# A change to a kernel

A Trainium2 kernel in raw Bass. Each change is traced through the code before it is run; then its result is given, and at the end why.

## The inputs

The reference program's inputs, by name, type and shape:

~~~text
x: float32 [8, 256, 128]
ctx_768: float32 [8, 256, 96]
L0_xattn_W_Q: float32 [128, 128]
L0_xattn_W_K: float32 [96, 128]
L0_xattn_W_V: float32 [96, 128]
L0_xattn_W_O: float32 [128, 128]
L0_xattn_ln_lat_g: float32 [128]
L0_xattn_ln_lat_b: float32 [128]
L0_xattn_ln_in_g: float32 [96]
L0_xattn_ln_in_b: float32 [96]
L0_ffn_W_r: float32 [128, 128]
L0_ffn_W_k: float32 [128, 128]
L0_ffn_W_v: float32 [128, 128]
L0_ffn_mu_r: float32 [128]
L0_ffn_mu_k: float32 [128]
L1_xattn_Wq: float32 [128, 128]
L1_xattn_bq: float32 [128]
L1_xattn_Wk: float32 [96, 128]
L1_xattn_bk: float32 [128]
L1_xattn_Wv: float32 [96, 128]
L1_xattn_bv: float32 [128]
L1_xattn_W1: float32 [128, 256]
L1_xattn_b1: float32 [256]
L1_xattn_W2: float32 [256, 128]
L1_xattn_b2: float32 [128]
L1_ffn_router_w: float32 [8, 128]
L1_ffn_w_gate: float32 [8, 256, 128]
L1_ffn_w_up: float32 [8, 256, 128]
L1_ffn_w_down: float32 [8, 128, 256]
L2_xattn_Wq: float32 [128, 128]
L2_xattn_bq: float32 [128]
L2_xattn_Wk: float32 [96, 128]
L2_xattn_bk: float32 [128]
L2_xattn_Wv: float32 [96, 128]
L2_xattn_bv: float32 [128]
L2_xattn_Wo: float32 [128, 128]
L2_xattn_bo: float32 [128]
L2_ffn_ln_g: float32 [128]
L2_ffn_ln_b: float32 [128]
L2_ffn_rW: float32 [128, 8]
L2_ffn_rb: float32 [8]
L2_ffn_W1: float32 [8, 128, 256]
L2_ffn_b1: float32 [8, 256]
L2_ffn_W2: float32 [8, 256, 128]
L2_ffn_b2: float32 [8, 128]
L3_xattn_ln1_g: float32 [128]
L3_xattn_ln1_b: float32 [128]
L3_xattn_ln2_g: float32 [96]
L3_xattn_ln2_b: float32 [96]
L3_xattn_Wq: float32 [128, 128]
L3_xattn_bq: float32 [128]
L3_xattn_Wk: float32 [96, 128]
L3_xattn_bk: float32 [128]
L3_xattn_Wv: float32 [96, 128]
L3_xattn_bv: float32 [128]
L3_xattn_Wo: float32 [128, 128]
L3_xattn_bo: float32 [128]
L3_ffn_gate_w: float32 [8, 128]
L3_ffn_w1: float32 [8, 128, 128]
L3_ffn_w2: float32 [8, 128, 128]
L3_ffn_w3: float32 [8, 128, 128]
L3_ffn_w1s: float32 [1, 128, 128]
L3_ffn_w2s: float32 [1, 128, 128]
L3_ffn_w3s: float32 [1, 128, 128]
~~~

## The kernel

This version passes the check below. Parts that the changes do not touch are left out, as marked.

~~~python
from contextlib import ExitStack
import math
import concourse.bass as bass
from concourse import mybir
import numpy as np
F32 = mybir.dt.float32
BF16 = mybir.dt.bfloat16
I32 = mybir.dt.int32
ALU = mybir.AluOpType
ACT = mybir.ActivationFunctionType
AX = mybir.AxisListType.X
P = 128
B = 8
T = 256
D = 128
C = 96
NT = B * T // P
EPS = 1e-5
NBLK = 4
BLK = B * T // NBLK
BT = BLK // P
E = 8
# ... lines 23 to 46 left out
ATT = ("att0", "att1", "att2")
# ... lines 48 to 50 left out
MOE = ("moe1", "moe2", "moe3")
SORTED = ("moe1", "moe2")
EXPERT = {"moe1": 768, "moe2": 512, "moe3": 384}
# ... lines 54 to 60 stand in the diff
def part_tiles(g):
    return E + (2 * P * len(PART[g]) - E) // P
# ... lines 63 to 91 left out
LATE_STEPS = {4: 2, 6: 3}
# ... lines 93 to 95 left out
TAKEN_OUT = -1e30
# ... lines 97 to 104 left out
RING = 8
# ... lines 106 to 124 left out
ALL_ATT = {s: (1, 8) for s in (*ATT, "att3")}
AT_ONCE = ("moe1", "moe2", "att3", "moe3")
GROUPS = {"moe1": PART, "moe2": PART, "att3": tuple(range(t, t + BT) for t in range(0, NT, BT)),
          "moe3": (range(0, BT), range(BT, 3 * BT), range(3 * BT, NT))}
# ... lines 129 to 144 stand in the diff
EVENTS = {
    "stats_taken": {**PER_BATCH, **NORM_GROUPS},
    "moments_ready": {**PER_BATCH, **NORM_GROUPS},
    "var_ready": {**PER_BATCH, **NORM_GROUPS},
    "rstd_ready": {**PER_BATCH, **NORM_GROUPS},
    "z_ready": {**PER_BATCH, **{s: (4, 1) for s in AT_ONCE}, **CHUNKED},
# ... lines 151 to 157 stand in the diff
    "qk_ready": ALL_ATT,
    "v_ready": ALL_ATT,
# ... lines 160 to 214 left out
    "picked": SORTED_PARTS,
# ... lines 216 to 221 stand in the diff
    "mid_y": PER_MID,
# ... lines 223 to 249 left out
def build(nc, args, out):
    counts = Counts()
    done = counts.done
    with ExitStack() as ctx:
        def sb(name, shape, dt=F32):
            return ctx.enter_context(nc.sbuf_tensor(name, shape, dt))
        sem = {name: ctx.enter_context(nc.semaphore(name)) for name in EVENTS}
# ... lines 257 to 266 left out
        stored = ctx.enter_context(nc.semaphore("stored"))
# ... lines 268 to 273 left out
        x_sb = sb("x_sb", [P, NT, D])
# ... lines 275 to 293 left out
        stats = sb("stats", [P, NT, 6])
# ... lines 295 to 310 left out
        exps = sb("exps", [P, RING, 2 * T])
# ... lines 312 to 325 left out
        ht = sb("ht", [P, 2, 2, BLK])
        late = stack[0][:, :, :, :].rearrange("p h a t -> p (h a t)").bitcast(F32).rearrange("p (n t) -> p n t", t=BLK)
# ... lines 328 to 342 left out
        share = sb("share", [P, 2, NT])
# ... lines 344 to 359 left out
        mix_rstd = sb("mix_rstd", [P, 2])
# ... lines 361 to 367 stand in the diff
        mid_hid = exps[:, 7, 2 * P:4 * P].rearrange("p (n d) -> p n d", d=P)
# ... lines 369 to 376 left out
        ps = ctx.enter_context(nc.psum_tensor("ps", [P, 8, 512], F32))
        TURN, SIDE = 4, 7
# ... lines 379 to 435 left out
        def chain(link):
            def beats(s):
                k = CHAIN_BEATS[H[s]][CHAIN.index(link)]
                return [] if k is None else [region_beats(s)[-1] + k - H[s]]
            return beats
# ... lines 441 to 445 left out
        def logits_at(s, tiles):
            if s in SORTED:
                first = GROUPS[s][0 if tiles[0] in GROUPS[s][0] else 1][0]
                bank, at = (SIDE, 0) if first else (TURN, 2 * T - len(GROUPS[s][0]) * E if s == "moe1" else 0)
                return ps[:, bank, at + (tiles[0] - first) * E:at + (tiles[-1] + 1 - first) * E]
            bank = SIDE if s == "moe3" or tiles[0] in GROUPS[s][1] else 5
            return ps[:, bank, tiles[0] * E:(tiles[-1] + 1) * E]
        def turn_bank(s, i):
# ... lines 454 to 461 stand in the diff
            return 2 + 2 * (p % 2)
        def turn_event(s, i):
            return 2 * i if s == "att3" else i
        def context_event(i):
# ... lines 466 to 471 stand in the diff
            n = B * ATT.index(s) + b - back
# ... lines 473 to 475 left out
        def wait(eng, name, stage, b, k=None):
            value = done(name, stage, b, k)
            if isinstance(value, int) and value <= 0:
                return
            eng.wait_ge(sem[name], value)
        def before(stage):
            names = [s for s in STAGES if s != "ffn0"]
            return names[names.index(stage) - 1] if names.index(stage) else None
        def after(stage):
            return STAGES[STAGES.index(stage) + 1]
        def wait_x(eng, stage):
            prev = before(stage)
            if prev:
                eng.wait_ge(sem["x_updated"], done("x_updated", prev, 99))
        def uses(s, b):
            return [st for st in ATT for i in range(B)
                    if home(st, i)[0] == home(s, b)[0] and (ATT.index(st), i) <= (ATT.index(s), b)]
        def stack_total(s, b):
# ... lines 494 to 500 stand in the diff
        def part_of(j):
# ... lines 502 to 561 left out
        def _(sp):
# ... lines 563 to 655 left out
                    pass_tiles("moe1")
# ... lines 657 to 671 left out
            pass_tiles("moe2")
            wait(sp, "y_psum", "moe2", 0)
            sp.dma_start(pack["moe3"][:, 0:cols["moe3"]], args["moe3"]).then_inc(loaded["moe3"], 16)
            def spread(i):
                blk = SPREAD[i]
                at = slice(blk * BLK, (blk + 1) * BLK)
                wait(sp, "wt_ready", "moe3", 0, i)
                sp.dma_start(scratch[:, at], wt[:, at]).then_inc(wt_out, 16)
                sp.wait_ge(wt_out, 16 * (i + 1))
            def load_scale(m):
                blk, e = UNITS[SCALED[m]]
# ... lines 683 to 695 stand in the diff
                sp.dma_start(mid_rows[:, j % AHEAD, :], gathered[1][j * P:(j + 1) * P, :]).then_inc(taken_in[j % AHEAD], 16)
# ... lines 697 to 703 left out
            spread(1)
# ... lines 705 to 711 stand in the diff
                load_rows(j)
# ... lines 713 to 719 left out
            for j in range(MID_TILES - MID_STORED, MID_TILES):
# ... lines 721 to 730 stand in the diff
            dve.memset(zt[:, :, 0:1], 0.0).then_inc(const_ready, 1)
# ... lines 732 to 752 left out
                last.then_inc(sem["stats_taken"], 1)
# ... lines 754 to 769 left out
                last.then_inc(sem["z_ready"], 1)
            def stats_all(s, g, tiles):
                if before(s) in SORTED:
                    wait(dve, "joined", before(s), 0, tiles[-1])
                elif tiles[-1] == NT - 1:
                    wait_x(dve, s)
                else:
                    wait(dve, "x_updated", before(s), tiles[-1] // 2)
                wait(dve, "rstd_ready", before(s), 99)
# ... lines 779 to 782 left out
                last.then_inc(sem["stats_taken"], 1)
                moments_all(s, g, tiles)
# ... lines 785 to 791 stand in the diff
                    last = dve.bn_aggr(moments[:, t, :], stats[:, t, :])
                last.then_inc(sem["moments_ready"], 1)
            def apply_all(s, g, tiles):
# ... lines 795 to 801 stand in the diff
                    last = dve.tensor_scalar(z[:, t, :], x_sb[:, t, :], moments[:, t, 0:1], rstd[:, 0, t:t + 1],
                                             ALU.subtract, ALU.mult)
                    if t in [chunk[-1] for chunk in chunks_of(s)]:
                        last.then_inc(sem["z_ready"], 1)
            def keep_of_norm(s):
                r1 = rstd[:, 1, :]
                dve.tensor_scalar(keep[:, 0, :], r1, 1.0, None, ALU.add).then_inc(sem["x_plus"], 1)
# ... lines 809 to 831 left out
                    .then_inc(sem["x_updated"], 1)
# ... lines 833 to 940 left out
            def single_head():
# ... lines 942 to 949 left out
                def take_sum(m):
                    wait(dve, "p_ready", s, m)
                    dve.reciprocal(rden3[:, m % 2, :], den3[:, m % 2, :]).then_inc(sem["rden_ready"], 1)
                def average(d):
                    wait(dve, "rden_ready", s, d)
                    wait(dve, "pv_psum", s, d)
                    wait(dve, "ot_psum", s, d - 1)
                    for t in range(2):
                        last = dve.tensor_scalar(o[:, t, :], ps[:, 1, T + t * D:T + (t + 1) * D], rden3[:, d % 2, t:t + 1], None,
                                                 ALU.mult)
                    last.then_inc(sem["o_ready"], 1)
                def add_output(n):
                    wait(dve, "proj_psum", s, n)
                    wait(dve, "xb_ready", s, n)
                    dve.tensor_tensor(x_sb[:, 2 * n:2 * n + 2, :], ps[:, 5, 2 * D:4 * D].rearrange("p (t c) -> p t c", t=2),
                                      xb3[n % 2][:, :, :], ALU.add).then_inc(sem["x_updated"], 1)
                def keep_values(p):
# ... lines 967 to 969 left out
                    dve.tensor_tensor(v2[:, p % 3, :, :], ps[:, 1, 0:2 * D].rearrange("p (t c) -> p t c", t=2), bv,
                                      ALU.add).then_inc(sem["v_ready"], 1)
                def finish_older(step):
                    d, n = step - 2, step - 3
                    if valid(n):
                        add_output(n)
# ... lines 976 to 994 stand in the diff
                        finish_older(step)
# ... lines 996 to 999 left out
                        stats_all(s, i, GROUPS[s][i])
# ... lines 1001 to 1024 stand in the diff
                n = len(GROUPS[s][g])
                def chain(ins):
                    k = steps_taken.get(s, 0)
                    ins.then_inc(sem["route_steps"], 1)
                    wait(dve, "route_steps", s, 0, k)
                    steps_taken[s] = k + 1
                def over(a):
                    return a.unsqueeze(2).to_broadcast([P, n, E])
                return (chain, over, index8.unsqueeze(1).to_broadcast([P, n, E]), lg[:, ts, :],
                        [r[:, ts, :] for r in rt], [r[:, ts] for r in rs], weights[:, ts, :])
            def route_logits(s, g):
                chain, over, idx, lgg, rtg, rsg, wg = router_of(s, g)
                lp = logits_at(s, GROUPS[s][g]).rearrange("p (n e) -> p n e", e=E)
                wait(dve, "logits_psum", s, 0, g)
                if s == "moe2":
                    rb = par(s, "rb").unsqueeze(1).to_broadcast([P, len(GROUPS[s][g]), E])
                    chain(dve.tensor_tensor(lgg, lp, rb, ALU.add))
                else:
                    chain(dve.tensor_copy(lgg, lp))
                chain(dve.tensor_reduce(rsg[0], lgg, AX, ALU.max))
                dve.tensor_tensor(rtg[0], lgg, over(rsg[0]), ALU.subtract).then_inc(sem["route_exp_in"], 1)
            def pick_by_logit(s, g, thirds=range(3)):
                chain, over, idx, lgg, rtg, rsg, wg = router_of(s, g)
                if 0 in thirds:
                    wait(dve, "route_exp_in", s, 0, g)
                    chain(dve.scalar_tensor_tensor(out=rtg[1], in0=rtg[0], scalar=0.0, in1=idx, op0=ALU.is_equal, op1=ALU.mult))
# ... lines 1051 to 1059 stand in the diff
                    chain(dve.tensor_tensor(rtg[1], over(rsg[2]), idx, ALU.is_equal))
            def take_shares(s, g):
                chain, over, idx, lgg, rtg, rsg, wg = router_of(s, g)
                ts = slice(GROUPS[s][g][0], GROUPS[s][g][-1] + 1)
                wait(dve, "route_exp", s, 0, g)
# ... lines 1065 to 1095 stand in the diff
                    wait(dve, "ranks_psum", s, 0, g - 1)
                n = len(GROUPS[s][g])
                dve.tensor_copy(picks[:, 0, 0:n, :], rtg[2])
                dve.tensor_tensor(picks16[:, 0:n, :], rtg[2], rtg[1], ALU.add).then_inc(sem["picked"], 1)
                chain(dve.tensor_copy(picks[:, 1, 0:n, :], rtg[1]))
            def place_tokens(s, g, part):
                chain, over, idx, e_all, rtg, rsg, wg = router_of(s, g)
                tiles, at = GROUPS[s][g], lists_of(s)
                n, ts = len(tiles), slice(tiles[0], tiles[-1] + 1)
                ranks, picked = ranks_at(s, g), picks[:, :, 0:n, :]
# ... lines 1106 to 1125 left out
                    dve.tensor_copy(placed[:, :, ts], place[:, :, 0:n]).then_inc(sem["placed_ready"], 1)
# ... lines 1127 to 1150 left out
                last.then_inc(sem["joined"], 1)
# ... lines 1152 to 1194 left out
            def sorted_tiles(s):
                down_bias = load_down_bias(s, 0) if s == "moe2" else None
                for j in range(-2, ALL_TILES + 2):
# ... lines 1198 to 1212 left out
                    if 0 <= j - 2:
# ... lines 1214 to 1219 left out
                        else:
                            b2 = par(s, "b2")[:, bass.ds(down_bias, D)]
                            dve.tensor_tensor(y_kept[:, i, :], ps[:, 3 + j % 2, 0:D], b2, ALU.add).then_inc(sem["y_ready"], 1)
                            down_bias = load_down_bias(s, j - 1) if j - 1 < ALL_TILES else None
                    if j <= ALL_TILES:
                        beside_later_tile(s, j)
# ... lines 1226 to 1248 stand in the diff
                wait(dve, "y_psum", s, 0, n - 2)
                dve.tensor_tensor(ht[:, n % 2, 0, :], ps[:, 2 * (n % 2) + 1, :], gated[:, n % 2, :], ALU.mult)\
                    .then_inc(sem["h_ready"], 1)
            def scale_input(n):
                s, m = "moe3", SCALED.index(n)
                blk = UNITS[n][0]
                dve.wait_ge(scale_in[m % 2], 16 * (m // 2 + 1))
                wait(dve, "up_psum", s, 0, SCALED[m - 2]) if m >= 2 else None
                dve.tensor_tensor(zs[:, m % 2, :].rearrange("p (b t) -> p b t", b=2),
                                  zt[:, 2 * blk:2 * blk + 2, 1:1 + T],
# ... lines 1259 to 1268 stand in the diff
                if 0 <= j + 2 < MID_TILES:
# ... lines 1270 to 1282 left out
            def join_rows(t):
                for k in range(2):
                    n, landed = mid_fetch(t, k)
                    dve.wait_ge(back_in[n], landed)
                    last = dve.tensor_tensor(x_sb[:, t, :], back[:, n, :], x_sb[:, t, :], ALU.add)
                    if k == 0:
                        router_of("moe3", 1)[0](last)
                last.then_inc(sem["joined"], 1)
            def last_layer():
                dve.wait_ge(loaded["moe3"], whole("moe3"))
                for n in range(len(UNITS) + 1):
                    if n:
                        mul_h(n - 1)
# ... lines 1296 to 1309 stand in the diff
                    stats_all(s, len(NORMED[s]) - 1, NORMED[s][-1])
# ... lines 1311 to 1326 left out
        def _(pool):
# ... lines 1328 to 1334 stand in the diff
                ts = slice(tiles[0], tiles[-1] + 1)
# ... lines 1336 to 1358 left out
            def add_bias(s, d):
                wait(pool, "mixed", "ffn0", 99) if s == "att1" and d == B - 1 else None
                wait(pool, "x_updated", s, d - (2 if s == "att3" else 1))
                wait(pool, "joined", before(s), 0, 2 * d + 1) if before(s) in SORTED else None
                bo = par(s, "bo").unsqueeze(1).to_broadcast([P, 2, D])
                to = xb3[d % 2] if s == "att3" else xb
                pool.tensor_tensor(to[:, :, :], x_sb[:, 2 * d:2 * d + 2, :], bo, ALU.add).then_inc(sem["xb_ready"], 1)
# ... lines 1366 to 1509 left out
            for s in STAGES:
# ... lines 1511 to 1518 left out
                if s == "att3":
                    make_rstd_all(s, 1, GROUPS[s][1])
                    for t in range(2 * FETCHED_EARLY, NT):
# ... lines 1522 to 1527 left out
                        if t == 13:
                            make_rstd_all(s, 2, GROUPS[s][2])
# ... lines 1530 to 1545 stand in the diff
                    for t in MID:
# ... lines 1547 to 1549 left out
        def _(act):
            act.wait_ge(const_ready, 2)
            def copy_turned(s, p):
                wait(act, "zt_psum", s, p)
                wait(act, "qk_psum", s, p - 1)
# ... lines 1555 to 1562 left out
                last.then_inc(sem["zt_ready"], 1)
            def copy_all(s, chunks=range(4)):
                if chunks[0] == 0:
# ... lines 1566 to 1572 stand in the diff
                    if s in ("moe2", "att3"):
# ... lines 1574 to 1576 left out
                    last.then_inc(sem["zt_ready"], 1)
# ... lines 1578 to 1700 left out
            def route_exp(s, g):
                ts = slice(GROUPS[s][g][0], GROUPS[s][g][-1] + 1)
                if s in SORTED:
                    wait(act, "picked", s, 0, g)
                    nc.scalar.activation(rs[3][:, ts], rs[1][:, ts], ACT.Exp).then_inc(sem["route_exp"], 1)
                    return
                wait(act, "route_exp_in", s, 0, g)
                nc.scalar.activation(lg[:, ts, :], rt[0][:, ts, :], ACT.Exp).then_inc(sem["route_exp"], 1)
            def copy_weights(s, i):
                wait(act, "wt_psum", s, 0, SPREAD.index(i))
                nc.scalar.activation(wt[:, i * BLK:(i + 1) * BLK], ps[0:E, wt_bank(s, i), :], ACT.Copy)\
                    .then_inc(sem["wt_ready"], 1)
            def scale_rows(t):
                for k in range(2):
                    nc.scalar.activation(scaled[:, 2 * (t - MID[0]) + k, :], z[:, t, :], ACT.Copy, scale=share[:, k, t:t + 1])\
# ... lines 1716 to 1732 stand in the diff
                if n == 9:
                    copy_weights(s, SPREAD[1])
            def copy_context(i):
                s = "att3"
                wait(act, "zt_psum", s, 0, context_event(i))
                nc.scalar.activation(ctxt_sb[:, 2 * i * T:2 * (i + 1) * T], ps[0:C, 7, :],
                                     ACT.Identity, bias=par(s, "cb", C), scale=par(s, "cg", C))\
                    .then_inc(sem["zt_ready"], 1)
            def single_head():
                s = "att3"
                scale = float(D) ** -0.5
                def copy_pt(d):
                    wait(act, "pt_psum", s, d)
                    wait(act, "pv_psum", s, d - 1)
                    nc.scalar.activation(pt[:, :], ps[:, 3, :], ACT.Copy).then_inc(sem["pt_ready"], 1)
                def take_exp(m):
# ... lines 1749 to 1758 left out
                def copy_ot(n):
                    wait(act, "ot_psum", s, n)
                    wait(act, "proj_psum", s, n - 1)
                    nc.scalar.activation(ot[:, :], ps[:, 5, 0:T], ACT.Copy).then_inc(sem["ot_ready"], 1)
                def copy_older(step):
                    d, n = step - 2, step - 3
                    if valid(n):
                        copy_ot(n)
                    if valid(d):
                        copy_pt(d)
# ... lines 1769 to 1777 left out
                for step in range(B):
                    if step in LATE_STEPS:
                        copy_older(step)
                        take_exp(step - 1)
# ... lines 1782 to 1801 stand in the diff
                if e == 2:
# ... lines 1803 to 1913 left out
        def _(pe):
            pe.wait_ge(const_ready, 5)
            def turn(s, p):
                wait(pe, "z_ready", s, p)
# ... lines 1918 to 1922 left out
                last.then_inc(sem["zt_psum"], 1)
            def turn_all(s, chunks=range(4)):
                for i in chunks:
                    wait(pe, "z_ready", s, 0, i)
# ... lines 1927 to 1936 stand in the diff
                        wait(pe, "zt_ready", s, 0, turn_event(s, i - 1))
                    for k, t in enumerate(chunks_of(s)[i]):
                        last = pe.transpose(ps[:, turn_bank(s, i), k * P:(k + 1) * P], z[:, t, :], ident)
                    last.then_inc(sem["zt_psum"], 1)
            def logits(s, g, tiles=None):
# ... lines 1942 to 1948 stand in the diff
                if tiles[-1] == GROUPS[s][g][-1]:
# ... lines 1950 to 1969 stand in the diff
            def turn_o(s, d, bank):
# ... lines 1971 to 2076 left out
                        .then_inc(sem["qk_psum"], 1)
# ... lines 2078 to 2194 left out
                last.then_inc(sem["zt_psum"], 1)
            def single_head():
                s = "att3"
                def turn_probs(d):
                    wait(pe, "p_ready", s, d)
                    wait(pe, "pt_ready", s, d - 1)
                    for kt in range(2):
                        for t in range(2):
                            last = pe.transpose(ps[:, 3, kt * T + t * P:kt * T + (t + 1) * P],
                                                prob[:, t, kt * P:(kt + 1) * P], ident)
                    last.then_inc(sem["pt_psum"], 1)
                def average(d):
                    wait(pe, "pt_ready", s, d)
                    wait(pe, "v_ready", s, d + 1 if d + 2 in LATE_STEPS else d + 2)
                    wait(pe, "o_ready", s, d - 1)
                    for t in range(2):
                        for kt in range(2):
                            last = pe.matmul(ps[:, 1, T + t * D:T + (t + 1) * D], pt[:, kt * T + t * P:kt * T + (t + 1) * P],
                                             v2[:, d % 3, kt, :], start=(kt == 0), stop=(kt == 1))
                    last.then_inc(sem["pv_psum"], 1)
# ... lines 2215 to 2217 left out
                def project(n):
                    project_o(s, n, 5, 2 * D)
# ... lines 2220 to 2225 left out
                        .then_inc(sem["qk_psum"], 1)
# ... lines 2227 to 2241 left out
                for step in range(B):
                    p, d, n = step, step - 2, step - 3
                    late = step in LATE_STEPS
# ... lines 2245 to 2261 left out
                    if not late:
# ... lines 2263 to 2282 stand in the diff
                    pe.wait_ge(loaded[first], 16)
# ... lines 2284 to 2288 left out
                    turn(first, 1)
# ... lines 2290 to 2295 stand in the diff
                    last = pe.matmul(ranks[:, back_by:n + 1, :], ones16[:, :], picks16[:, 0:n + 1 - back_by, :], start=False,
                                     stop=(back_by == n), skip_group_check=True)
                last.then_inc(sem["ranks_psum"], 1)
# ... lines 2299 to 2345 left out
            def unit_up(n):
                s, (blk, e) = "moe3", UNITS[n]
# ... lines 2348 to 2353 stand in the diff
                last.then_inc(sem["up_psum"], 1)
            def unit_down(n):
# ... lines 2356 to 2369 stand in the diff
                s = "moe3"
                if j + 2 < MID_TILES:
                    i, landed = mid_row(j + 2)
                    pe.wait_ge(taken_in[i], landed)
                    wait(pe, "taken_ready", s, 0, j + 1) if j >= -1 else wait(pe, "h_ready", s, 0, SORTED_FROM - 2)
                    pe.transpose(ps[:, 2, 0:P], mid_rows[:, i, :], ident).then_inc(sem["taken_psum"], 1)
                if 0 <= j + 1 < MID_TILES:
                    wait(pe, "taken_ready", s, 0, j + 1)
                    wait(pe, "up_copied", s, 0, j + 1)
                    wait(pe, "ht_ready", s, 0, j - 1) if j >= 1 else wait(pe, "wt_ready", s, 0, len(SPREAD) - 1)
# ... lines 2380 to 2392 left out
            def last_layer():
                s = "moe3"
                for n in range(len(UNITS)):
                    if n == SORTED_FROM:
                        load_experts(s, slice(PART_AT[1], PART_AT[1] + REGISTERS))
                        for j in range(-2, MID_TILES + 2):
                            mid_tile(j) if j < MID_TILES + 1 else None
                            if j == -2:
# ... lines 2401 to 2406 stand in the diff
                unit_down(len(UNITS) - 1)
            for s in STAGES:
# ... lines 2409 to 2411 left out
                if s == "att2":
                    wait(pe, "y_ready", before(s), 0)
# ... lines 2414 to 2443 left out
        one.update(bq=col(bq), bk=col(bk), bv=col(f[name + "bv"][averages_order(s)]) if s in H else row(f[name + "bv"]))
# ... lines 2445 to 2481 left out
        at = 0
# ... lines 2483 to 2502 left out
~~~

## The check

Each version is built for the chip and then run in the instruction-level simulator with its race detector on. The run must end, and the outputs must be finite and agree with the reference within bounds. A version can fail by a data race, a semaphore race, a deadlock, NaN or inf, wrong values, a read of memory that it has not written, or a refusal by the build. The simulator fills memory that was never written with NaN and refuses most reads of bytes that still belong to an earlier tile. The race detector takes semaphore waits and drains, with what follows from them, as order. Queue order serves between TensorE's matmuls and transposes, except in the row-tile case below; on another engine it does not order a compute instruction's write after an earlier compute instruction's read, whatever the distance. It also counts as data races, when nothing orders them, two engines on one PSUM bank and 32-partition quadrant, reads included; two matmuls from different row tiles of one tiling mode into one bank and quadrant; and two Pool instructions in which different Q7 cores both read or both write the same 16 partitions, the cores being counted from each operand's start partition. A wait on an engine's compute instruction covers its earlier compute instructions. Most reads of SBUF or PSUM bytes last written under another tensor's name are refused, padding included.

## Change 1, to the kernel above

~~~diff
--- before.py
+++ after.py
@@ -54,7 +54,8 @@
 PARTS = 2
 FIRST_PART = 4
 PART = (range(0, 2 * FIRST_PART), range(2 * FIRST_PART, NT))
-NORMED = {"moe1": (range(0, 6), range(6, 8), range(8, 14), range(14, NT)), "moe2": (range(0, 6), range(6, 8), range(8, 14), range(14, NT))}
+NORMED = {"moe1": (range(0, 6), range(6, 8), range(8, 14), range(14, NT)), "moe2": (range(0, 6), range(6, 8), range(8, 14), range(14, NT)),
+          "moe3": tuple(range(t, t + 4) for t in range(0, NT, 4))}
 CHUNKS = {"moe1": ((0, 1, 2, 3), (4, 5), (6, 7), (8, 9, 10, 11), (12, 13), (14, 15)),
           "moe2": ((0, 1, 2, 3), (4, 5), (6, 7), (8, 9, 10, 11), (12, 13), (14, 15))}
 TURN_BANKS = {"moe1": (4, 4, 4, 0, 1, 5), "moe2": (4, 4, 4, 0, 1, 5), "att3": (6, 6, 6, 6), "moe3": (6, 7, 6, 7)}
@@ -129,16 +130,19 @@
 MID = GROUPS["moe3"][1]
 MID_TILES = TILES[1]
 MID_STORED = 5
-UNITS = [(0, e) for e in (E, *range(E))] + [(1, E), (2, E)] + [(3, e) for e in (E, *range(E))]
+UNITS = [(1, E), (2, E)] + [(0, e) for e in (E, *range(E))] + [(3, e) for e in (E, *range(E))]
 SORTED_FROM = 11
 SCALED = [n for n, (blk, e) in enumerate(UNITS) if e < E]
 BLOCK_ENDS = [n for n, (blk, _) in enumerate(UNITS) if n + 1 == len(UNITS) or UNITS[n + 1][0] != blk]
+BLOCKS = [UNITS[n][0] for n in BLOCK_ENDS]
+SUM_BANK = {1: 5, 2: 4, 0: 5, 3: 4}
+JOIN_UNITS = {SORTED_FROM + 4 + i: (i,) for i in range(5)} | {len(UNITS): (5, 6)}
 SPREAD = (0, NBLK - 1)
 PER_UNIT = (len(UNITS), 1)
 PER_MID = {"moe3": (MID_TILES, 1)}
 PARTS_OF = {s: len(GROUPS[s]) for s in MOE}
 ROUTE_STEPS = {"moe1": 33, "moe2": 33, "moe3": 30}
-NORM_GROUPS = {s: (len(NORMED[s] if s in SORTED else GROUPS[s]), 1) for s in AT_ONCE}
+NORM_GROUPS = {s: (len(NORMED[s] if s in MOE else GROUPS[s]), 1) for s in AT_ONCE}
 CHUNKED = {s: (len(CHUNKS[s]), 1) for s in SORTED}
 PER_TILE = {s: (ALL_TILES, 1) for s in SORTED}
 SORTED_PARTS = {**{s: (PARTS, 1) for s in SORTED}, "moe3": (1, 1)}
@@ -151,7 +155,7 @@
     "zt_psum": {**PER_BATCH, **{s: (4, 1) for s in AT_ONCE}, **CHUNKED, "att3": (8, 1)},
     "zt_ready": {**PER_BATCH, **{s: (4, 1) for s in AT_ONCE}, **CHUNKED, "att3": (8, 1)},
     "x_plus": {"moe2": (2 + NT, 1)},
-    "x_updated": {**ALL_ATT, "moe3": (1, 4)},
+    "x_updated": {**ALL_ATT, "moe3": (len(BLOCKS), 1)},
     "joined": {**{s: (NT, 1) for s in SORTED}, "moe3": (len(MID), 1)},
     "qk_psum": ALL_ATT,
     "v_psum": ALL_ATT,
@@ -216,6 +220,7 @@
     "ranks_psum": SORTED_PARTS,
     "placed_ready": SORTED_PARTS,
     "experts_ready": SORTED_PARTS,
+    "shares_ready": {"moe3": (1, 1)},
     "scaled_ready": {"moe3": (2 * len(MID), 1)},
     "mid_up": PER_MID,
     "mid_gate": PER_MID,
@@ -361,7 +366,7 @@
         v2 = exps[:, 0:2, :].rearrange("p r c -> p (r c)")[:, 0:3 * 2 * D].rearrange("p (i t c) -> p i t c", i=3, t=2)
         prob = exps[:, 2, :].rearrange("p (t k) -> p t k", t=2)
         pt = exps[:, 3, :]
-        scaled = exps[:, 0:4, :].rearrange("p r c -> p (r c)").rearrange("p (n d) -> p n d", d=P)
+        scaled = late[:, 4:8, :].rearrange("p n t -> p (n t)").rearrange("p (n d) -> p n d", d=P)
         mid_rows = exps[:, 4:6, :].rearrange("p r c -> p (r c)").rearrange("p (n d) -> p n d", d=P)
         mid_up_kept = exps[:, 6, :].rearrange("p (n c) -> p n c", n=2)
         mid_rows_t = exps[:, 7, 0:2 * P].rearrange("p (n d) -> p n d", d=P)
@@ -454,8 +459,6 @@
             return TURN_BANKS[s][i]
         def chunks_of(s):
             return CHUNKS[s] if s in SORTED else tuple(range(4 * i, 4 * i + 4) for i in range(4))
-        def last_chunk(s, g):
-            return [i for i, chunk in enumerate(chunks_of(s)) if chunk[-1] <= GROUPS[s][g][-1]][-1]
         def qk_bank(s, p):
             return 6 if s == EARLY[0] and p <= 1 else TURN
         def scores_bank(p):
@@ -466,6 +469,8 @@
             return 2 * i + 1
         def wt_bank(s, i):
             return (6, SIDE)[SPREAD.index(i)]
+        def chunk_before_weights(i):
+            return (2, 3)[SPREAD.index(i)]
         def mix_at(what, heads):
             return MIX_BEATS[what][heads == 16]
         def batch_before(s, b, back):
@@ -494,7 +499,7 @@
             return sum(16 * len(SLOTS[st]) * HALVES[st] for st in uses(s, b))
         def ranks_at(s, g):
             n = len(GROUPS[s][g])
-            bank, at = ((TURN if s == "moe2" else SIDE, P), (5, 0))[g]
+            bank, at = (6, 0) if s == "moe3" else ((TURN if s == "moe2" else SIDE, P), (5, 0))[g]
             return ps[:, bank, at:at + (n + 1) * E].rearrange("p (n e) -> p n e", e=E)
         def whole(s):
             return 16 * PIECES.get(s, 1)
@@ -683,13 +688,14 @@
                 wait(sp, "zs_ready", "moe3", 0, m - 2) if m >= 2 else None
                 src = scratch[e:e + 1, blk * BLK:(blk + 1) * BLK].broadcast_to([P, BLK])
                 sp.dma_start(scale_sb[:, m % 2, :], src).then_inc(scale_in[m % 2], 16)
-            def store(blk):
+            def store(tiles):
+                blk = tiles[0] // BT
                 if blk in SPREAD:
-                    wait(sp, "x_updated", "moe3", blk)
+                    wait(sp, "x_updated", "moe3", 0, BLOCKS.index(blk))
                 else:
-                    wait(sp, "joined", "moe3", 0, blk * BT + BT - 1 - MID[0])
-                sp.dma_start(out.rearrange("(n p) d -> p n d", p=P)[:, blk * BT:(blk + 1) * BT, :],
-                             x_sb[:, blk * BT:(blk + 1) * BT, :]).then_inc(stored, 16)
+                    wait(sp, "joined", "moe3", 0, tiles[-1] - MID[0])
+                sp.dma_start(out.rearrange("(n p) d -> p n d", p=P)[:, tiles[0]:tiles[-1] + 1, :],
+                             x_sb[:, tiles[0]:tiles[-1] + 1, :]).then_inc(stored, 16)
             def load_rows(j):
                 if j >= AHEAD:
                     wait(sp, "taken_psum", "moe3", 0, j - AHEAD)
@@ -705,7 +711,6 @@
             ahead = len([n for n in SCALED if n < SORTED_FROM])
             for m in range(E, ahead):
                 load_scale(m)
-            store(0)
             for k in range(IN_FLIGHT):
                 sp.wait_ge(sent[k], 16 * len(range(k, 2 * (PARTS * NT + len(MID)), IN_FLIGHT)))
             for j in range(AHEAD):
@@ -721,10 +726,12 @@
                 store_rows(j)
             for m in range(ahead + 2, len(SCALED)):
                 load_scale(m)
-            store(NBLK - 1)
-            store(1)
-            store(2)
-            sp.wait_ge(stored, 16 * NBLK)
+            store(range(0, BT))
+            store(MID[0:4])
+            store(MID[4:7])
+            store(range(NT - BT, NT))
+            store(MID[7:8])
+            sp.wait_ge(stored, 16 * (NBLK + 1))
         @block.vector
         def _(dve):
             dve.memset(neghalf[:, :, :], -0.5).then_inc(const_ready, 1)
@@ -785,7 +792,11 @@
             def take_early_stats(s, b):
                 wait(dve, "x_updated", s, b)
                 for t in (2 * b, 2 * b + 1):
-                    dve.bn_stats(stats[:, t, :], x_sb[:, t, :])
+                    last = dve.bn_stats(stats[:, t, :], x_sb[:, t, :])
+                for g, tiles in enumerate(NORMED["moe3"] if s == "att3" else ()):
+                    if t == tiles[-1]:
+                        last.then_inc(sem["stats_taken"], 1)
+                        moments_all("moe3", g, tiles)
             def moments_all(s, g, tiles):
                 wait(dve, "stats_taken", s, 0, g)
                 for t in tiles:
@@ -795,7 +806,7 @@
                 wait(dve, "moments_ready", s, 0, g)
                 wait(dve, "rstd_ready", s, 0, g)
                 if s == "moe3":
-                    wait(dve, "zt_psum", "att3", 0, turn_event("att3", last_chunk(s, g)))
+                    wait(dve, "zt_psum", "att3", 0, turn_event("att3", g))
                 else:
                     wait(dve, "zt_psum", before(s), 99)
                 for t in tiles:
@@ -976,19 +987,14 @@
                     if valid(d):
                         take_sum(d)
                         average(d)
-                def take_early_stats(b):
-                    wait(dve, "x_updated", s, b)
-                    for t in (2 * b, 2 * b + 1):
-                        last = dve.bn_stats(stats[:, t, :], x_sb[:, t, :])
-                    for g, tiles in enumerate(GROUPS["moe3"]):
-                        if t == tiles[-1]:
-                            last.then_inc(sem["stats_taken"], 1)
-                            moments_all("moe3", g, tiles)
                 for step in range(B):
                     if step == 0:
                         apply_all(s, 1, GROUPS[s][1])
                     if step in LATE_STEPS:
                         finish_older(step)
+                    if step == 6:
+                        take_early_stats(s, 3)
+                        apply_all("moe3", 1, NORMED["moe3"][1])
                     keep_values(step)
                     take_max(step)
                     if step not in LATE_STEPS:
@@ -1001,24 +1007,26 @@
                     if step + 1 in LATE_STEPS:
                         i = LATE_STEPS[step + 1]
                         apply_all(s, i, GROUPS[s][i])
-                    if step >= 3:
-                        take_early_stats(step - 3)
+                    if step >= 3 and step != 6:
+                        take_early_stats(s, step - 3)
                     if step == 5:
-                        apply_all("moe3", 0, GROUPS["moe3"][0])
-                    if step == 7:
-                        route_logits("moe3", 0)
-                finish_older(B)
-                take_early_stats(B - 3)
-                route_pick("moe3", 0, (0,))
-                add_output(B - 2)
+                        apply_all("moe3", 0, NORMED["moe3"][0])
+                route_logits("moe3", 0)
+                take_sum(B - 2)
+                average(B - 2)
+                add_output(B - 3)
+                take_early_stats(s, B - 3)
+                pick_by_logit("moe3", 0, (0, 1))
                 take_sum(B - 1)
                 average(B - 1)
-                route_pick("moe3", 0, (1,))
+                add_output(B - 2)
+                apply_all("moe3", 2, NORMED["moe3"][2])
+                pick_by_logit("moe3", 0, (2,))
+                add_output(B - 1)
                 route_weights("moe3", 0)
-                apply_all("moe3", 1, GROUPS["moe3"][1])
-                take_early_stats(B - 2)
-                add_output(B - 1)
-                take_early_stats(B - 1)
+                route_logits("moe3", 1)
+                pick_by_logit("moe3", 1)
+                mark_picks("moe3", 1)
             steps_taken = {}
             def router_of(s, g):
                 ts = slice(GROUPS[s][g][0], GROUPS[s][g][-1] + 1)
@@ -1051,9 +1059,9 @@
                     chain(dve.tensor_reduce(rsg[2], rtg[1], AX, ALU.min))
                     chain(dve.tensor_tensor(rtg[2], over(rsg[2]), idx, ALU.is_equal))
                 if 1 in thirds:
-                    chain(dve.scalar_tensor_tensor(out=rtg[0], in0=rtg[2], scalar=TAKEN_OUT, in1=rtg[0], op0=ALU.mult, op1=ALU.add))
-                    chain(dve.tensor_reduce(rsg[1], rtg[0], AX, ALU.max))
-                    chain(dve.tensor_tensor(rtg[1], rtg[0], over(rsg[1]), ALU.is_equal))
+                    chain(dve.scalar_tensor_tensor(out=rtg[1], in0=rtg[2], scalar=TAKEN_OUT, in1=rtg[0], op0=ALU.mult, op1=ALU.add))
+                    chain(dve.tensor_reduce(rsg[1], rtg[1], AX, ALU.max))
+                    chain(dve.tensor_tensor(rtg[1], rtg[1], over(rsg[1]), ALU.is_equal))
                 if 2 in thirds:
                     chain(dve.tensor_tensor(rtg[1], rtg[1], idx, ALU.mult))
                     chain(dve.tensor_reduce(rsg[2], rtg[1], AX, ALU.min))
@@ -1065,31 +1073,25 @@
                 chain(dve.tensor_scalar(rsg[0], rsg[3], 1.0, None, ALU.add))
                 chain(dve.reciprocal(share[:, 0, ts], rsg[0]))
                 chain(dve.tensor_tensor(share[:, 1, ts], rsg[3], share[:, 0, ts], ALU.mult))
-            def route_pick(s, g, rounds=(0, 1)):
-                chain, over, idx, e_all, rtg, rsg, wg = router_of(s, g)
-                for r in rounds:
-                    src = e_all if r == 0 else rtg[0]
-                    if r == 0:
-                        wait(dve, "route_exp", s, 0, g)
-                        chain(dve.tensor_reduce(rsg[0], e_all, AX, ALU.add))
-                        chain(dve.reciprocal(rsg[3], rsg[0]))
-                    chain(dve.tensor_reduce(rsg[1], src, AX, ALU.max))
-                    if (s, g) == ("moe3", 1):
-                        chain(dve.tensor_tensor(share[:, r, MID[0]:MID[-1] + 1], rsg[1], rsg[3], ALU.mult))
-                    chain(dve.tensor_tensor(rtg[1], src, over(rsg[1]), ALU.is_equal))
-                    chain(dve.tensor_tensor(rtg[1], rtg[1], idx, ALU.mult))
-                    chain(dve.tensor_reduce(rsg[2], rtg[1], AX, ALU.min))
-                    chain(dve.tensor_tensor(rtg[2 - r], over(rsg[2]), idx, ALU.is_equal))
-                    if r == 0:
-                        chain(dve.scalar_tensor_tensor(out=rtg[0], in0=rtg[2], scalar=-2.0, in1=e_all,
-                                                       op0=ALU.mult, op1=ALU.add))
             def route_weights(s, g):
                 chain, over, idx, e_all, rtg, rsg, wg = router_of(s, g)
                 chain(dve.tensor_tensor(rtg[2], rtg[2], rtg[1], ALU.add))
+                wait(dve, "route_exp", s, 0, g)
+                chain(dve.tensor_reduce(rsg[0], e_all, AX, ALU.add))
+                chain(dve.reciprocal(rsg[3], rsg[0]))
                 chain(dve.tensor_tensor(rtg[2], rtg[2], e_all, ALU.mult))
                 dve.tensor_tensor(wg, rtg[2], over(rsg[3]), ALU.mult).then_inc(sem["weights_ready"], 1)
                 assert all(steps_taken[t] == 2 * ROUTE_STEPS[t] for t in SORTED), steps_taken
                 wait(dve, "weights_ready", s, 0, min(g, 1))
+            def take_both_shares(s, g):
+                chain, over, idx, e_all, rtg, rsg, wg = router_of(s, g)
+                ts = slice(GROUPS[s][g][0], GROUPS[s][g][-1] + 1)
+                wait(dve, "route_exp", s, 0, g)
+                chain(dve.tensor_reduce(rsg[0], e_all, AX, ALU.add))
+                chain(dve.tensor_tensor(rtg[0], rtg[1], e_all, ALU.mult))
+                chain(dve.reciprocal(share[:, 0, ts], rsg[0]))
+                chain(dve.tensor_reduce(rsg[3], rtg[0], AX, ALU.add))
+                dve.tensor_tensor(share[:, 1, ts], rsg[3], share[:, 0, ts], ALU.mult).then_inc(sem["shares_ready"], 1)
             def mark_picks(s, g):
                 chain, over, idx, e_all, rtg, rsg, wg = router_of(s, g)
                 if part_index(s, g):
@@ -1226,23 +1228,24 @@
             def beside_unit(n):
                 s = "moe3"
                 if n == 1:
-                    route_logits(s, 1)
+                    take_both_shares(s, 1)
                 if n == 2:
-                    route_pick(s, 1)
-                if n == 3:
-                    mark_picks(s, 1)
-                    apply_all(s, 2, GROUPS[s][2])
-                if n == 4:
                     place_tokens(s, 1, 0)
                     place_tokens(s, 1, 1)
-                if n == 5:
+                    for b in (B - 2, B - 1):
+                        take_early_stats("att3", b)
+                if n == 3:
                     place_tokens(s, 1, 2)
+                if n == 4:
+                    apply_all(s, 3, NORMED[s][3])
                 if n == 6:
                     route_logits(s, 2)
                 if n == 7:
-                    route_pick(s, 2)
+                    pick_by_logit(s, 2)
                 if n == 8:
                     route_weights(s, 2)
+                for i in JOIN_UNITS.get(n, ()):
+                    join_rows(MID[i])
             def mul_h(n):
                 s = "moe3"
                 wait(dve, "gate_done", s, 0, n)
@@ -1259,10 +1262,10 @@
                                   scale_sb[:, m % 2, :].rearrange("p (b t) -> p b t", b=2), ALU.mult)\
                     .then_inc(sem["zs_ready"], 1)
             def add_block(q):
-                blk = BLOCK_ENDS.index(q)
+                blk = UNITS[q][0]
                 wait(dve, "y_psum", "moe3", 0, q)
                 xs = x_sb[:, blk * BT:(blk + 1) * BT, :]
-                dve.tensor_tensor(xs, xs, ps[:, 4 + blk % 2, :].rearrange("p (t c) -> p t c", t=BT), ALU.add)\
+                dve.tensor_tensor(xs, xs, ps[:, SUM_BANK[blk], :].rearrange("p (t c) -> p t c", t=BT), ALU.add)\
                     .then_inc(sem["x_updated"], 1)
             def mid_tile(j):
                 s = "moe3"
@@ -1296,14 +1299,16 @@
                     if n == SORTED_FROM:
                         for j in range(-2, MID_TILES + 2):
                             mid_tile(j)
+                    if n < SCALED[0]:
+                        beside_unit(n)
                     if n + 1 in SCALED:
                         scale_input(n + 1)
                     if n - 2 in BLOCK_ENDS:
                         add_block(n - 2)
-                    beside_unit(n)
+                    if n >= SCALED[0]:
+                        beside_unit(n)
                 add_block(len(UNITS) - 1)
-                for t in MID:
-                    join_rows(t)
+                join_rows(MID[-1])
             def experts(s):
                 dve.wait_ge(loaded[s], whole(s))
                 if s in SORTED:
@@ -1328,7 +1333,7 @@
             def make_rstd_all(s, g, tiles):
                 wait(pool, "moments_ready", s, 0, g)
                 if s == "moe3":
-                    wait(pool, "z_ready", "att3", 0, last_chunk(s, g))
+                    wait(pool, "z_ready", "att3", 0, g)
                 else:
                     wait(pool, "z_ready", before(s), 99)
                 wait(pool, "x_plus", "moe2", 99) if s == "att3" else None
@@ -1530,16 +1535,19 @@
                     add_bias(s, 2)
                     make_rstd_all(s, 3, GROUPS[s][3])
                     add_bias(s, 3)
-                    make_rstd_all("moe3", 0, GROUPS["moe3"][0])
-                    for d in range(4, B):
-                        if d == 7:
-                            make_rstd_all("moe3", 1, GROUPS["moe3"][1])
-                        add_bias(s, d)
+                    make_rstd_all("moe3", 0, NORMED["moe3"][0])
+                    add_bias(s, 4)
+                    add_bias(s, 5)
+                    make_rstd_all("moe3", 1, NORMED["moe3"][1])
+                    add_bias(s, 6)
+                    add_bias(s, 7)
+                    make_rstd_all("moe3", 2, NORMED["moe3"][2])
                 else:
-                    make_rstd_all(s, 2, GROUPS[s][2])
                     for t in MID:
                         for k in range(2):
                             send_scaled(t, k)
+                        if t == MID[2]:
+                            make_rstd_all(s, 3, NORMED[s][3])
                     for i in range(KEPT):
                         pool.wait_ge(y_out[i], 16 * len(range(i, PARTS * ALL_TILES + MID_TILES, KEPT)))
                     pool.wait_ge(wt_out, 16 * len(SPREAD))
@@ -1566,7 +1574,7 @@
                     act.wait_ge(loaded[s], whole(s))
                 for i in chunks:
                     wait(act, "zt_psum", s, 0, turn_event(s, i))
-                    wait(act, "qk_psum", before(s), 99) if s in MOE and not (s == "moe3" and i == 0) else None
+                    wait(act, "qk_psum", before(s), 2 * i + 1 if s == "moe3" else 99) if s in MOE else None
                     chunk = chunks_of(s)[i]
                     dst = zt[:, chunk[0] // 2:chunk[-1] // 2 + 1, 1:1 + T]
                     src = ps[:, turn_bank(s, i), 0:len(chunk) * P].rearrange("p (b t) -> p b t", t=T)
@@ -1716,17 +1724,12 @@
                         .then_inc(sem["scaled_ready"], 1)
             def beside_unit(n):
                 s = "moe3"
-                if n == 0:
-                    copy_all(s, [1])
-                    copy_all(s, [2])
                 if n == 1:
-                    route_exp(s, 1)
-                if n == 3:
-                    wait(act, "picked", s, 0, 0)
-                if 3 <= n < 7:
-                    scale_rows(MID[2 * (n - 3)])
-                    scale_rows(MID[2 * (n - 3) + 1])
-                if n == 4:
+                    wait(act, "shares_ready", s, 0)
+                if 1 <= n < 5:
+                    scale_rows(MID[2 * (n - 1)])
+                    scale_rows(MID[2 * (n - 1) + 1])
+                if n == 5:
                     copy_all(s, [3])
                 if n == 6:
                     route_exp(s, 2)
@@ -1782,20 +1785,25 @@
                         copy_chunk(LATE_STEPS[step])
                         copy_queries(step)
                         continue
+                    if step == 7:
+                        copy_all("moe3", [0])
+                        copy_all("moe3", [1])
                     copy_queries(step)
                     copy_older(step)
                     if step == 1:
                         copy_chunk(1)
-                    if step == 7:
-                        copy_all("moe3", [0])
                     if step:
                         take_exp(step - 1)
-                copy_older(B)
+                copy_pt(B - 2)
+                copy_ot(B - 3)
+                take_exp(B - 1)
+                copy_pt(B - 1)
                 route_exp("moe3", 0)
-                take_exp(B - 1)
-                copy_older(B + 1)
+                copy_ot(B - 2)
                 copy_ot(B - 1)
+                copy_all("moe3", [2])
                 copy_weights("moe3", 0)
+                route_exp("moe3", 1)
                 nc.scalar.activation(nbias[:, 0:1], neghalf[:, 0, 0:1], ACT.Silu)
             def beside_last_tiles(e):
                 first = EARLY[0]
@@ -1927,10 +1935,10 @@
                     if s == "moe3":
                         if i < 2:
                             wait(pe, "zt_ready", before(s), 99)
-                        if i % 2:
-                            wait(pe, "route_exp_in", s, 0, i // 2)
-                        elif i:
-                            wait(pe, "wt_ready", s, 0, 0)
+                        if i == 2:
+                            wait(pe, "zt_ready", s, 0, 0)
+                        if i == 3:
+                            wait(pe, "route_exp_in", s, 0, 1)
                     if s in SORTED and i and turn_bank(s, i) == turn_bank(s, i - 1):
                         wait(pe, "zt_ready", s, 0, i - 1)
                     if s == "att3" and i:
@@ -1942,7 +1950,8 @@
                 pe.wait_ge(loaded[s], whole(s))
                 tiles = GROUPS[s][g] if tiles is None else tiles
                 chunk = [i for i, c in enumerate(chunks_of(s)) if tiles[-1] in c][0]
-                wait(pe, "zt_ready", s, 0, chunk)
+                wait(pe, "zt_ready", s, 0, max(chunk, 1) if s == "moe3" else chunk)
+                wait(pe, "route_exp_in", s, 0, g - 1) if s == "moe3" and g else None
                 for t in tiles:
                     last = pe.matmul(logits_at(s, [t]), zt[:, t // 2, 1 + (t % 2) * P:1 + (t % 2 + 1) * P],
                                      par(s, "router"), start=True, stop=True)
@@ -1950,20 +1959,15 @@
                     last.then_inc(sem["logits_psum"], 1)
             def turn_weights(s, i):
                 wait(pe, "weights_ready", s, 0, SPREAD.index(i))
-                wait(pe, "zt_ready", s, 0, i)
+                wait(pe, "zt_ready", s, 0, chunk_before_weights(i))
                 for t in range(BT):
                     last = pe.transpose(ps[0:E, wt_bank(s, i), t * P:(t + 1) * P], weights[:, i * BT + t, :], ident)
                 last.then_inc(sem["wt_psum"], 1)
             def beside_unit(n):
                 s = "moe3"
-                if n == 0:
-                    turn_all(s, [1, 2])
-                if n == 1:
-                    logits(s, 1)
-                if n == 4:
-                    rank_tokens(s, 1)
+                if n == 5:
                     turn_all(s, [3])
-                if n == 5:
+                if n == 6:
                     logits(s, 2)
                 if n == 9:
                     turn_weights(s, SPREAD[1])
@@ -2263,20 +2267,22 @@
                         project(n) if valid(n) else None
                         average(d) if valid(d) else None
                     if p == 6:
-                        turn_all("moe3", [0])
-                    if p == 7:
-                        logits("moe3", 0)
+                        turn_all("moe3", [0, 1])
+                turn_probs(B - 2)
                 turn_average(B - 3)
-                turn_probs(B - 2)
+                logits("moe3", 0)
+                average(B - 2)
                 project(B - 3)
-                average(B - 2)
+                turn_probs(B - 1)
+                logits("moe3", 1, MID[0:4])
                 turn_average(B - 2)
-                turn_probs(B - 1)
+                average(B - 1)
                 project(B - 2)
-                average(B - 1)
                 turn_average(B - 1)
+                project(B - 1)
+                turn_all("moe3", [2])
+                logits("moe3", 1, MID[4:8])
                 turn_weights("moe3", 0)
-                project(B - 1)
             def beside_last_tiles(e):
                 first = EARLY[0]
                 if e == 2:
@@ -2290,6 +2296,7 @@
             def rank_tokens(s, g):
                 n = len(GROUPS[s][g])
                 wait(pe, "picked", s, 0, part_index(s, g))
+                wait(pe, "wt_ready", s, 0, 0) if s == "moe3" else None
                 ranks = ranks_at(s, g)
                 pe.matmul(ranks[:, 0:n, :], upper16[:, :], picks16[:, 0:n, :], start=True, stop=False, skip_group_check=True)
                 for back_by in range(1, n + 1):
@@ -2348,6 +2355,8 @@
                 wait(pe, "h_ready", s, 0, n - 2)
                 if e < E:
                     wait(pe, "zs_ready", s, 0, SCALED.index(n))
+                else:
+                    wait(pe, "zt_ready", s, 0, blk)
                 rhs = zs[:, SCALED.index(n) % 2, :] if e < E else zt[:, 2 * blk:2 * blk + 2, 1:1 + T]
                 for k in range(2):
                     last = pe.matmul(ps[:, 2 * (n % 2) + k, :], weights_of(e)[k], rhs, start=True, stop=True)
@@ -2356,14 +2365,12 @@
                 s, (blk, e) = "moe3", UNITS[n]
                 first = n == 0 or n - 1 in BLOCK_ENDS
                 wait(pe, "h_ready", s, 0, n)
-                if first and blk == 0:
+                if n == 0:
                     wait_x(pe, s)
-                if first and blk == 1:
-                    wait(pe, "placed_ready", s, 0)
-                if first:
-                    wait(pe, "x_updated", s, blk - 2)
+                if first and BLOCKS.index(blk) >= 2:
+                    wait(pe, "x_updated", s, 0, BLOCKS.index(blk) - 2)
                 for t in range(BT):
-                    last = pe.matmul(ps[:, 4 + blk % 2, t * D:(t + 1) * D], ht[:, n % 2, 0, t * P:(t + 1) * P],
+                    last = pe.matmul(ps[:, SUM_BANK[blk], t * D:(t + 1) * D], ht[:, n % 2, 0, t * P:(t + 1) * P],
                                      weights_of(e)[2], start=(first and t == 0), stop=(n in BLOCK_ENDS), skip_group_check=True)
                 last.then_inc(sem["y_psum"], 1)
             def mid_tile(j):
@@ -2401,6 +2408,8 @@
                                 unit_down(n - 1)
                         wait(pe, "y_ready", s, 0, MID_TILES - 1)
                     unit_up(n)
+                    if n == 1:
+                        rank_tokens(s, 1)
                     if n and n != SORTED_FROM:
                         unit_down(n - 1)
                     beside_unit(n)
~~~

### Trace

1. Hunks in order.
 - `NORMED["moe3"]`: four groups of 4 tiles.
 - `UNITS` starts with (1,E),(2,E); new `BLOCKS`, `SUM_BANK`, `JOIN_UNITS`; `NORM_GROUPS` counts.
 - `x_updated` of moe3 becomes (4,1); new event `shares_ready`.
 - `scaled` moves from `exps` to `late[:,4:8]`.
 - `last_chunk` goes; `chunk_before_weights` comes; moe3 ranks move to bank 6.
 - SP: `store` takes tiles, five stores.
 - DVE: early stats shared, group index for z and rstd, new attention tail, `pick_by_logit` keeps `rtg[0]`, `take_both_shares`, new `beside_unit`, `add_block` banks, earlier joins.
 - Pool: four rstd groups.
 - ACT: zt copies 0 and 1 at step 7, reordered tail.
 - PE: matching turns, logits, ranks, unit waits and banks.

2. Constants. There are 20 units; `BLOCK_ENDS` = [0,1,10,19], `BLOCKS` = [1,2,0,3]. Unit 11 is (3,E), so `SORTED_FROM` still fits. `SCALED` = 3..10 and 12..19. `add_block` runs for 0,1,10,19, giving 4 increments of `x_updated`. `joined` gets one per unit 15..19, two at n=20 and one after: 8. `stored` gets 5×16, as waited. All close.

3. Stats, rstd and z. Groups end at tiles 3,7,11,15, hence batches 1,3,5,7. Is any old `moments` or `z` still being read? `make_rstd_all` waits `"z_ready", "att3", 0, g` and `apply_all` waits `turn_event("att3", g)` = 0,2,4,6; att3 also has groups of four tiles, so indices match. `moments_all` waits on a DVE increment that is later than att3's apply. Closed.

4. Can step 6 deadlock? DVE does `finish_older(6)` (adds batch 3), then group 1 stats, then waits for rstd 1. Pool reaches it after `add_bias(5)`, which waits for `x_updated` 3, already given. PE's `turn_all("moe3", [0, 1])` waits for z_ready 1, after p=6's earlier work. ACT copies both at the start of step 7. No cycle.

5. zt and banks 6 and 7. Chunk i overwrites batches 2i, 2i+1, with `qk_psum` 2i+1 and the later turn's `zt_psum` waited; chunks 0 and 1 are overwritten after PE has passed p=6. Bank 7: logits 0 wait for zt_ready 1, logits 1 for `route_exp_in` 0, chunk 3 for `route_exp_in` 1. Bank 6: chunk 2 waits for zt_ready 0, weights for zt_ready 2, ranks for `wt_ready` 0. Each reader precedes the next writer. Weights in bank 7 wait for zt_ready 3, and `weights_ready` 1 follows logits 2's read. Closed.

6. Attention tail as a graph. PE: turn_probs 6, turn_average 5, logits 0, average 6, project 5, turn_probs 7, half logits 1, turn_average 6, average 7, project 6, turn_average 7, project 7, turn 2, rest of logits 1, weights. DVE's `route_logits("moe3", 0)` needs only zt copied at ACT step 7 and o_ready 5 from DVE step 7. ACT gives copy_pt 6, copy_ot 5, exp 7, copy_pt 7 in the needed order. DVE `apply_all("moe3", 2, ...)` needs Pool's rstd 2, after add_bias 7, which needs x_updated 5, already added. Weights 0 need route_exp 0, given by ACT before copy_ot 6. No circle.

7. Bank 5 in that tail. Previously `add_output(n)` came before `average(n+1)`, so o_ready(n+1) also covered DVE's read of projection n. Now DVE does `average(B - 2)` then `add_output(B - 3)`. Can PE's turn_average(6) write bank 5 columns 0:T while batch 5's projection is read there? The Trainium skill's PSUM page treats any two engines on one bank and quadrant as a collision, whatever the columns. An o_ready wait alone would not order it, and neither would logits 1's wait on `route_exp_in` 0. The bodies of `turn_average` and `turn_o` are left out; a wait on x_updated(n−1) there would close it without a cycle, since add_output 5 needs only projection 5 and add_output 6 only projection 6. The same holds for batch 7. This stays open.

8. Router. ACT reads `rt[0]` for exp while DVE picks; the pick now writes `rtg[1]` only, each step chained, so no race. The value is unchanged: the first pick gets −1e30 added and the maximum is taken. `take_both_shares` overwrites `rtg[0]` only after `route_exp` 1. Share 0 is 1/sum because the maximum logit was subtracted (exp is 1); share 1 is e2/sum. `mark_picks` does not change `rtg[1]`. ACT waits `shares_ready` before scaling; that also covers z of tiles 4 to 11. The values are right.

9. `scaled` needs 16×128 = 2048 floats; `late[:,4:8]` has 4×512 = 2048. Who else uses that range of `late` is left out.

10. Units. unit_up 0 and 1 wait for zt_ready 1 and 2; unit 2 is (0,E) and waits for zt_ready 0. unit_down(0) waits for all of att3's x, which clears bank 5's old reads. Block 0 waits x_updated index 0, the add from bank 5; block 3 waits index 1, from bank 4. DVE at n=2 does beside_unit first (ranks come from PE n=1), then scale_input(3) and add_block(0). unit_up(3) needs only that scale. No cycle.

11. Middle part. Across mid tiles bank 5 now holds block 0's sum. `mid_tile`'s printed part uses bank 2; its remaining banks are left out, so a clash with bank 5 cannot be shown either way. Printed waits still protect the banks of units 9 and 10.

12. Tail. Pool makes rstd 3 after three sent tiles; these need ACT's scaling from n=1 and DVE's placing at n=2, both before DVE's apply at n=4. PE and ACT turn chunk 3 at n=5, logits 2 follow at n=6. Joins at n≥15 read x added at n=2 and 3; many chained route waits lie between, so the same-engine read after write is ordered. `store(MID[4:7])` waits joined 6, and tile 11 joined 7. Each block store waits for its index in `BLOCKS`. Closed.

13. Weighing. Nothing printed fails on every schedule. The riskiest access is bank 5 in step 7, resting on an unseen wait; `turn_average` occupies three left-out lines, room for a wait beside the `turn_o` call. Next are bank 5 in the middle part and the range of `late`. Counts, deadlock paths and values close. Forecast: pass, with a PSUM bank race as the main alternative.

Verdict before the run: it passes the check (chance of passing: 64 in 100).

### Result

The version passed the check. It also gave the right result on a Trainium2 chip.

## Why change 1 passed

A near version failed with a data race:

~~~text
PsumBankConflict: PSUM bank conflict (core 0): PE WRITE(ps) and the earlier DVE READ(ps) both use PSUM bank 7, partitions 0-31, and nothing orders them: the earlier instruction is DVE instruction #1256 and engine PE is only synchronized with DVE instructions through #1253.
Prior Instruction I-4081 : DVE TensorCopy wait:S[logits_psum]>=5 out=[dt.float32@lg_set:[[128, 128], [1, 32]]] in=[dt.float32@ps_set+3584:[[4096, 128], [1, 32]]]  update:S[route_steps]++1
[cut]
~~~

From that version to this one:

~~~diff
--- before.py
+++ after.py
@@ -1952,4 +1952,5 @@
                 chunk = [i for i, c in enumerate(chunks_of(s)) if tiles[-1] in c][0]
                 wait(pe, "zt_ready", s, 0, max(chunk, 1) if s == "moe3" else chunk)
+                wait(pe, "route_exp_in", s, 0, g - 1) if s == "moe3" and g else None
                 for t in tiles:
                     last = pe.matmul(logits_at(s, [t]), zt[:, t // 2, 1 + (t % 2) * P:1 + (t % 2 + 1) * P],
~~~

Bank 7 is where the near version broke. In moe3, `logits_at` puts every token group there, and DVE's `route_logits` copies a group out. In the kernel before the change, chunk 1 was turned into bank 7 in `beside_unit(0)` under `wait(pe, "route_exp_in", s, 0, i // 2)`. Group 1's logits came later on the same queue and inherited that order.

The change turns chunks 0 and 1 at `p == 6`, before group 0's logits, so that inherited wait is lost. `logits("moe3", 1, MID[0:4])` now follows `logits("moe3", 0)` after one average, one projection and the turns of one batch's probabilities, and none of them waits for group 0's copy.

The version restores it: `wait(pe, "route_exp_in", s, 0, g - 1) if s == "moe3" and g else None`. DVE increments `route_exp_in` on the subtraction after the chained `tensor_copy`, so the wait covers the read.

The near version lacks only that line. Its message shows the copy at `ps_set+3584`, which is 7 × 512, reading 32 values, or 4 tiles × 8 experts: group 0. PE was synchronized through #1253 and the read is #1256. The PE write is not named; in PE's printed order the next write to bank 7 after group 0's logits is group 1's first half. The message and the PSUM skill page state the rule: two engines may not use one bank and quadrant unordered, whatever the columns. The wait adds no cycle, because the DVE copy waits only for group 0's logits and, by queue order, DVE's earlier work, none of which needs group 1's logits.

The trace in hindsight. The forecast was right. Step 5 decided it: "logits 1 for `route_exp_in` 0".

Step 6 is false in "needs only zt copied at ACT step 7 and o_ready 5": `turn_probs(B - 2)` stands before `logits("moe3", 0)` on PE and waits for `p_ready` 6 and `pt_ready` 5. Step 7 is false in "add_output 5 needs only projection 5": it also waits for `xb_ready` 5; likewise 6. Step 8 is false in "the pick now writes `rtg[1]` only": `pick_by_logit` also writes `rtg[2]`, `rsg[1]` and `rsg[2]`; what matters is that it no longer writes `rtg[0]`, which ACT reads. Step 10 is false in "unit_up(3) needs only that scale": it also waits for `h_ready` 1, which DVE's `mul_h(1)` gives earlier at n=2. None of these breaks the findings of no cycle and no race.

Steps 7, 9, 11 and 13 rested on left-out lines, and step 13 guessed at a wait in `turn_average`. The pass settles in the simulator that bank 5 and the range of `late` raise no fault there. Step 13 ranked bank 5 riskiest in this version; the near version broke in bank 7, for lack of the wait that step 5 names.

To carry over. When a change moves a PSUM write earlier on TensorE's queue, list the waits that later writes to the same bank inherited from it, and check that each later write still waits for the last reader of that bank by another engine.
